# A change to a kernel

A Trainium2 kernel in raw Bass. Each change is traced through the code before it is run; then its result is given, and at the end why.

## The inputs

The reference program's inputs, by name, type and shape:

~~~text
L0_attn_a_x: float32 [2, 512, 256]
L0_attn_a_w_qkv: float32 [5120, 256]
L0_attn_a_w_o: float32 [256, 2048]
L0_attn_a_q_norm_w: float32 [128]
L0_attn_a_q_norm_b: float32 [128]
L0_attn_a_k_norm_w: float32 [128]
L0_attn_a_k_norm_b: float32 [128]
L0_attn_b_Wq: bfloat16 [256, 256]
L0_attn_b_bq: bfloat16 [256]
L0_attn_b_Wk: bfloat16 [256, 64]
L0_attn_b_bk: bfloat16 [64]
L0_attn_b_Wv: bfloat16 [256, 64]
L0_attn_b_bv: bfloat16 [64]
L0_attn_b_Wo: bfloat16 [256, 256]
L0_ffn_router_w: float32 [64, 256]
L0_ffn_router_bias: float32 [64]
L0_ffn_gate_w: float32 [64, 64, 256]
L0_ffn_up_w: float32 [64, 64, 256]
L0_ffn_down_w: float32 [64, 256, 64]
L0_ffn_sh_gate_w: float32 [2, 256, 256]
L0_ffn_sh_up_w: float32 [2, 256, 256]
L0_ffn_sh_down_w: float32 [2, 256, 256]
~~~

## The kernel

This version passes the check below. Parts that the changes do not touch are left out, as marked.

~~~python
from contextlib import ExitStack
import numpy as np
import concourse.bass as bass
from concourse import mybir
F32 = mybir.dt.float32
BF16 = mybir.dt.bfloat16
U32 = mybir.dt.uint32
ACT = mybir.ActivationFunctionType
ALU = mybir.AluOpType
AX = mybir.AxisListType.X
ds = bass.ds
P = 128
B, S, D = 2, 512, 256
N = B * S
NT = N // P
ST = S // P
KT = D // P
LN_EPS, HEAD_EPS = 1e-5, 1e-6
H, KV, HD = 16, 4, 128
REP = H // KV
QC, KC = REP * HD, HD
COLS = QC + 2 * KC + QC
BH, BKV, BD = 16, 4, 16
BCOLS = (BH + 2 * BKV) * BD
SPLITS = 8
E, TOPK, F, CAP, SF = 64, 4, 64, 32, 512
SLOTS = E * CAP
EG = P // CAP
GROUPS = E // EG
LOW = 16300
ROUTE = 38
FT = SF // P
SCORE_AT = [2 * S - P, 2 * S, S, 0]
TURNED_AT = [0, S, 2 * S, 2 * S - P]
WIDE = 2 * S + 2 * P
IN_BANK = [[3], [2, 0], [1]]
NB = len(IN_BANK)
def program(nc, t, out, upto=4):
    with ExitStack() as ctx:
        def sb(name, shape, dt=F32, stack=ctx):
            return stack.enter_context(nc.sbuf_tensor(name, shape, dt))
        def sem(name):
            return ctx.enter_context(nc.semaphore(name))
        ps = ctx.enter_context(nc.psum_tensor("ps", [P, 8, 512], F32))
        wide = ps[:, 4:7, :].rearrange("p a b -> p (a b)")
# ... lines 46 to 48 left out
        ident = sb("ident", [P, P])
        identb = sb("identb", [P, P], BF16)
        maskb = sb("maskb", [P, P], BF16)
# ... lines 52 to 57 left out
        negmax = sb("negmax", [P, 2, ST])
        rinv = sb("rinv", [P, ST])
# ... lines 60 to 70 left out
        ma = sb("ma", [P, REP + 1, HD], F32, in_a)
        mb = sb("mb", [P, REP + 1, HD], F32, in_a)
# ... lines 73 to 79 left out
        qT = sb("qT", [P, 2, REP, S], F32, in_a)
        kT = sb("kT", [P, 2, S], F32, in_a)
        vA = sb("vA", [P, 2, ST, HD], F32, in_a)
        gate = sb("gate", [P, 2, ST, REP, HD], F32, in_a)
        pT = sb("pT", [P, WIDE], F32, in_a)
        probs = sb("probs", [P, WIDE], F32, in_a)
        oA = sb("oA", [P, ST, HD], F32, in_a)
# ... lines 87 to 127 left out
        QK = (BH + BKV) * BD
# ... lines 129 to 148 left out
        xg_dram = nc.dram_tensor("xg_rows", [SLOTS, D], F32).ap()
        y_dram = nc.dram_tensor("y_rows", [SLOTS, D], F32).ap()
# ... lines 151 to 166 left out
        kv_mm = sem("kv_mm")
# ... lines 168 to 170 left out
        v_done = sem("v_done")
# ... lines 172 to 176 left out
        rotA_done = sem("rotA_done")
        rotB_done = sem("rotB_done")
        rope_done = sem("rope_done")
        qk_turned = sem("qk_turned")
        qkT_done = sem("qkT_done")
        s_mm = sem("s_mm")
        max_done = sem("max_done")
        exp_done = sem("exp_done")
        p_turned = sem("p_turned")
        pT_done = sem("pT_done")
        pv_mm = sem("pv_mm")
        rinv_done = sem("rinv_done")
        o_done = sem("o_done")
        o_turned = sem("o_turned")
        oT_done = sem("oT_done")
# ... lines 192 to 250 left out
        TILES, HEADS = 2 * KV * ST, 2 * KV * REP
        LAST = HEADS + REP + 1
        def steps(eng, body):
            first = REP + 2
            for s in range(first):
                body(s, s)
            with eng.Fori(0, KV - 1) as i:
                for c in range(8):
                    body(i * 8 + (first + c), first + c, i)
            for s in range(first + 8 * (KV - 1), LAST):
                body(s, s)
        def small_steps(eng, b, body):
            for u in range(6):
                body(b * BH + u, u)
            with eng.Fori(0, BKV - 2) as i:
                for c in range(4):
                    body(i * 4 + (b * BH + 6 + c), 6 + c, i)
            for u in range(BH - 2, BH + 2):
                body(b * BH + u, u)
        def bank_set(u):
            first = 4 * (u % 2)
            return ps[:, first:first + NB, :].rearrange("p a b -> p (a b)")
        def key_head(r, i):
            return r // 4 if i is None else i + r // 4
        def group_of(r, i):
            return r // 8 if i is None else i + r // 8
        block = ctx.enter_context(nc.Block())
        @block.sync
        def _(sp):
            sp.dma_start(x[:, 0:ST, :], t["x"][0].rearrange("(n p) d -> p n d", p=P)).then_inc(ld_x[0], 16)
            sp.dma_start(x[:, ST:NT, :], t["x"][1].rearrange("(n p) d -> p n d", p=P)).then_inc(ld_x[1], 16)
            sp.dma_start(ident[:], t["ident"]).then_inc(ld_const, 16)
            sp.dma_start(cosf[:], t["cosf"]).then_inc(ld_const, 16)
            sp.dma_start(sinf[:], t["sinf"]).then_inc(ld_const, 16)
            sp.dma_start(nvec[:], t["nvec"]).then_inc(ld_const, 16)
            sp.dma_start(identb[:], t["identb"]).then_inc(ld_const, 16)
            sp.dma_start(maskb[:], t["maskb"]).then_inc(ld_const, 16)
            for g in range(KV):
                if g >= 2:
# ... lines 290 to 293 left out
            if upto >= 2:
                sp.wait_ge(oT_done, HEADS)
                for tile, name in ((wsg, "w_sgate"), (wsu, "w_sup"), (wsd, "w_sdown"), (wr, "w_router"),
                                   (rbias, "rbias"), (iota, "iota"), (parity, "parity"), (tri, "tri"), (ones, "ones")):
# ... lines 298 to 306 left out
            def small_heads():
                pass
            def experts(l):
                sp.wait_ge(rows_out, (l + 1) * TOPK * NT * 16)
                sp.wait_ge(sh_h, (l + 1) * 8)
                sp.dma_start(xg[:], xg_dram.rearrange("(g p) d -> p g d", p=P)).then_inc(xg_in, 16)
                for g in range(GROUPS):
                    sp.wait_ge(yg_done, l * GROUPS + g + 1)
                    sp.dma_start(y_dram[g * P:(g + 1) * P, :], yg[:, g % 2]).then_inc(y_out[g % 2], 16)
# ... lines 316 to 325 left out
        def _(pool):
            pool.memset(half[:], -0.5).then_inc(half_ready, 1)
            pool.wait_ge(half_ready, 1)
            def layernorm(r):
                pool.wait_ge(ln_var, r + 1)
                pool.tensor_tensor(ln_rs[:], ln_ve[:], half[:, 0:NT], ALU.pow).then_inc(ln_rstd, 1)
            layernorm(0)
            def step(s, r, i=None):
                if r < TILES:
# ... lines 335 to 340 left out
                    if r >= 1:
                        pool.wait_ge(rope_done, s)
                    pool.tensor_tensor(ma[:, 0:REP], nq[:, 0:REP], rotA[:, 0, n:n + 1].broadcast_to([P, REP, HD]),
                                       ALU.mult).then_inc(rotA_done, 1)
                    pool.tensor_tensor(ma[:, REP], nq[:, REP], rotA[:, 1, n], ALU.mult).then_inc(rotA_done, 1)
            pool.wait_ge(tab_ready, 1)
            steps(pool, step)
            def small_heads():
                layernorm(2)
                pool.memset(bv[:], 0.0).then_inc(bv_zero, 1)
                for b in range(B):
                    for n in range(ST):
                        m = b * ST + n
                        pool.wait_ge(b_qkv, m + 1)
                        if b == 0 and n == 0:
                            pool.wait_ge(ld_b, 3 * 16)
                        if b > 0 and n == 0:
                            pool.wait_ge(b_pv, b * BKV)
                        if n > 0:
                            pool.wait_ge(b_step, m * 5)
                        for c, (a, z) in enumerate(((0, BH), (BH, BH + BKV))):
                            heads = lambda v: v[:, a * BD:z * BD].rearrange("p (h d) -> p h d", d=BD)
                            pool.tensor_tensor(heads(bt1), heads(bqkv[:]), bcos[:, n, c:c + 1].broadcast_to([P, z - a, BD]),
                                               ALU.mult).then_inc(b_cosp, 1)
            def experts(l):
                def hidden(c):
                    pool.wait_ge(sh_act, l * 8 + c + 1)
                    pool.wait_ge(sh_up, l * 8 + c + 1)
                    at = hsh[:, c % FT, (c // FT) * S:(c // FT + 1) * S]
                    pool.tensor_tensor(at, at, hup[:, c], ALU.mult).then_inc(sh_h, 1)
                if l == 0:
                    pool.wait_ge(wo_mm, NT)
                    pool.memset(xg[:], 0.0).then_inc(zero_ready, 1)
                if l == 0 and upto >= 3:
                    pool.dma_start(wb[:], t["w_bqkv"]).then_inc(ld_bw, 16)
                    pool.dma_start(wob[:], t["w_bo"]).then_inc(ld_bw, 16)
# ... lines 377 to 381 left out
                for n in range(NT):
                    for j in range(TOPK):
                        pool.indirect_dma_start(
                            out=xg_dram, out_offset=bass.IndirectOffsetOnAxis(ap=slot_to[:, j, n:n + 1], axis=0),
                            in_=xn[:, n], in_offset=None, bounds_check=SLOTS - 1, oob_is_err=False).then_inc(rows_out, 16)
                for c in range(4, 8):
                    hidden(c)
# ... lines 389 to 391 left out
                for n in range(NT):
                    if n >= 2 or l > 0:
                        pool.wait_ge(x_added, 2 * l * NT + NT + n - 1)
                    for j in range(TOPK):
                        pool.indirect_dma_start(
                            out=gath[:, n % 2, j], out_offset=None, in_=y_dram,
                            in_offset=bass.IndirectOffsetOnAxis(ap=slot_of[:, j, n:n + 1], axis=0),
                            bounds_check=SLOTS - 1, oob_is_err=False).then_inc(rows_in[n % 2], 16)
            if upto >= 2:
                experts(0)
            if upto >= 3:
                small_heads()
            if upto >= 4:
                experts(1)
        @block.scalar
        def _(act):
            def xnT_copies(r):
                for c in range(NT // 2):
                    act.wait_ge(xn_turned, r * NT + 2 * c + 2)
                    nc.scalar.copy(xnT[:, :, c * 2 * P:(c + 1) * 2 * P].rearrange("p k (n q) -> p n k q", n=2),
                                   ps[:, c, :].rearrange("p (n k q) -> p n k q", n=2, k=KT)).then_inc(xnT_ready, 1)
            xnT_copies(0)
            for c in range(2):
                act.wait_ge(tab_turned, c + 1)
                nc.scalar.copy(biasT[:, c], ps[:, 4 + c, :]).then_inc(tab_ready, 1)
            def step(s, r, i=None):
                if r < TILES:
                    st, n = (r // ST) % 2, r % ST
                    act.wait_ge(head_rs, s + 1)
                    if r >= 1:
                        act.wait_ge(rope_done, s)
                    for h in range(REP + 1):
                        src = ps[:, 0, h * HD:(h + 1) * HD] if h < REP else ps[:, 1, 0:HD]
                        nc.scalar.activation(nq[:, h], src, ACT.Identity, bias=hnm[:, h:h + 1],
                                             scale=hrs[:, h:h + 1]).then_inc(norm_done, 1)
                    act.wait_ge(kv_mm, s + 1)
                    if r >= REP + 1:
                        act.wait_ge(pv_mm, s - REP)
                    nc.scalar.copy(vA[:, st, n], ps[:, 1, KC:2 * KC]).then_inc(v_done, 1)
                if r >= REP and r < LAST - 1:
                    k = s - REP
                    kp = r % 2
                    if r >= REP + 1:
                        act.wait_ge(p_turned, k)
                    for bank, tiles in enumerate(IN_BANK):
                        act.wait_ge(max_done, k * NB + bank + 1)
                        for i4 in tiles:
                            at = SCORE_AT[i4]
                            op = nc.scalar.activation(probs[:, at:at + (i4 + 1) * P], wide[:, at:at + (i4 + 1) * P],
                                                      ACT.Exp, bias=negmax[:, kp, i4:i4 + 1],
                                                      accum_out=sums[:, kp, i4:i4 + 1])
                        op.then_inc(exp_done, 1)
                if r < TILES:
                    act.wait_ge(gate_mm, s + 1)
                    if r >= REP + 1:
                        act.wait_ge(o_done, (s - REP) * ST)
                    nc.scalar.activation(gate[:, st, n].rearrange("p h d -> p (h d)"), ps[:, 2, :], ACT.Tanh,
                                         scale=0.5).then_inc(gate_done, 1)
                if r >= REP + 1:
                    k5 = r - REP - 1
                    act.wait_ge(o_turned, s - REP)
                    g = group_of(k5, i)
                    dst = oT[:, ds(g * REP + k5 % REP, 1), (k5 // REP) % 2, :] if i is not None else \
                        oT[:, g * REP + k5 % REP:g * REP + k5 % REP + 1, (k5 // REP) % 2, :]
                    nc.scalar.copy(dst.rearrange("p a b -> p (a b)"), ps[:, 3, :]).then_inc(oT_done, 1)
                if r >= REP and r < LAST - 1:
                    act.wait_ge(p_turned, s - REP + 1)
                    for a, b in ((0, S), (S, 2 * S), (2 * S, WIDE)):
                        nc.scalar.copy(pT[:, a:b], wide[:, a:b]).then_inc(pT_done, 1)
            steps(act, step)
            def small_heads():
                xnT_copies(2)
                act.wait_ge(bv_zero, 1)
                def step(s, r, i=None):
                    if r < BH:
                        if r >= 2:
                            act.wait_ge(b_pturned, s - 1)
                        kp = r % 2
                        banks = bank_set(r)
                        for bank, tiles in enumerate(IN_BANK):
                            act.wait_ge(b_max, s * NB + bank + 1)
                            for i4 in tiles:
                                at = SCORE_AT[i4]
                                op = nc.scalar.activation(bp[:, kp, at:at + (i4 + 1) * P], banks[:, at:at + (i4 + 1) * P],
                                                          ACT.Exp, bias=negmax[:, kp, i4:i4 + 1],
                                                          accum_out=sums[:, kp, i4:i4 + 1])
                            op.then_inc(b_exp, 1)
                    if 1 <= r <= BH:
                        act.wait_ge(b_pturned, s)
                        banks = bank_set(r - 1)
                        for a, z in ((0, S), (S, 2 * S), (2 * S, WIDE)):
                            nc.scalar.copy(bpT[:, (r - 1) % 4, a:z], banks[:, a:z]).then_inc(b_pT, 1)
                    if r >= 5 and (r - 2) % 4 == 3:
                        g = key_head(r - 5, i)
                        act.wait_ge(b_pv, g + (b * BKV + 1))
                        dst = boT[:, g] if i is None else boT[:, ds(g, 1)].rearrange("p a b -> p (a b)")
                        nc.scalar.copy(dst, ps[:, 3, :]).then_inc(b_oT, 1)
                for b in range(B):
                    for n in range(ST):
                        m = b * ST + n
                        act.wait_ge(b_qkv, m + 1)
                        nc.scalar.copy(bv[:, n, :, 0:BD], bqkv[:, QK:].rearrange("p (h d) -> p h d", d=BD)).then_inc(b_v, 1)
                        act.wait_ge(b_parts, m + 1)
                        if m > 0:
                            act.wait_ge(b_turned, m)
                        for part, v in enumerate((bp1, bp2, br2)):
                            w = 3 if part < 2 else 2
                            qv = v[:, 0:BH * BD].rearrange("p (h d) -> p h d", d=BD).unsqueeze(2)
                            kv = v[:, BH * BD:].rearrange("p (h d) -> p h d", d=BD).unsqueeze(2)
                            nc.scalar.copy(bqs[:, :, 3 * part:3 * part + w], qv.broadcast_to([P, BH, w, BD])).then_inc(b_stack, 1)
                            nc.scalar.copy(bks[:, :, part::3], kv.broadcast_to([P, BKV, w, BD])).then_inc(b_stack, 1)
                    small_steps(act, b, step)
            def experts(l):
# ... lines 505 to 507 left out
                for c in range(8):
# ... lines 509 to 511 left out
                    act.wait_ge(sh_mm, (l * 8 + c + 1) * 2)
                    if l == 0 and c == 0:
                        act.wait_ge(xg_zeroed, 16)
                    nc.scalar.copy(hup[:, c], ps[:, 2 + c % 2, :]).then_inc(sh_up, 1)
                for g in range(GROUPS + 1):
                    if g < GROUPS:
                        u = l * GROUPS + g
                        act.wait_ge(xg_turned, u + 1)
                        nc.scalar.copy(xgT[:, g % 2].rearrange("p k s -> p (k s)"),
                                       ps[:, g % 2, 0:KT * P]).then_inc(xgT_done, 1)
                        act.wait_ge(gu_mm, u + 1)
# ... lines 523 to 525 left out
                    if g >= 1:
                        u = l * GROUPS + g - 1
                        act.wait_ge(hg_turned, u + 1)
                        nc.scalar.copy(hgT[:, (g - 1) % 2], ps[:, 4 + (g - 1) % 2, 0:P]).then_inc(hgT_done, 1)
            if upto >= 2:
                experts(0)
# ... lines 532 to 536 left out
        def _(dve):
            def layernorm(r):
# ... lines 539 to 547 left out
                dve.wait_ge(ln_aggr, (r + 1) * NT)
                dve.tensor_scalar(ln_ve[:], ln_mv[:, :, 1], LN_EPS, None, ALU.add).then_inc(ln_var, 1)
                dve.wait_ge(ln_rstd, r + 1)
                for n in range(NT):
# ... lines 552 to 554 left out
            dve.wait_ge(ld_const, 6 * 16)
            dve.tensor_scalar(nvec[:, 0:2], nvec[:, 0:2], HD ** -0.5, None, ALU.mult).then_inc(tab_step, 1)
            dve.wait_ge(tab_step, 1)
            def over_tiles(v, swapped=False):
                v = v.rearrange("p (a b) -> p a b", a=2)
                v = v[:, ::-1, :] if swapped else v
                return v.unsqueeze(1).broadcast_to([P, ST, 2, HD // 2])
            halves = lambda a: a.rearrange("p n (a b) -> p n a b", a=2)
            done = 1
            for c in range(2):
                w, b = nvec[:, 2 * c], nvec[:, 2 * c + 1]
                dve.tensor_tensor(halves(rotA[:, c]), halves(cosf[:]), over_tiles(w), ALU.mult).then_inc(tab_step, 1)
                dve.tensor_tensor(halves(rotB[:, c]), halves(sinf[:]), over_tiles(w, True), ALU.mult).then_inc(tab_step, 1)
                if c == 1:
                    dve.wait_ge(tab_turned, 1)
                ta, tb = gate[:, 0, 0], gate[:, 0, 1]
                dve.tensor_tensor(halves(ta), halves(cosf[:]), over_tiles(b), ALU.mult).then_inc(tab_step, 1)
                dve.tensor_tensor(halves(tb), halves(sinf[:]), over_tiles(b, True), ALU.mult).then_inc(tab_step, 1)
                done += 4
                dve.wait_ge(tab_step, done)
                dve.tensor_tensor(ta, ta, tb, ALU.add).then_inc(tab_step, 1)
                done += 1
            def step(s, r, i=None):
                if 1 <= r <= TILES:
                    m = r - 1
                    st, n = (m // ST) % 2, m % ST
                    if r == 1:
                        dve.wait_ge(tab_ready, 2)
                    dve.wait_ge(qk_turned, s)
                    dve.tensor_tensor(qT[:, st, :, n * P:(n + 1) * P], ps[:, 3, :].rearrange("p (h q) -> p h q", h=REP),
                                      biasT[:, 0:1, n * P:(n + 1) * P].broadcast_to([P, REP, P]), ALU.add).then_inc(qkT_done, 1)
                    dve.tensor_tensor(kT[:, st, n * P:(n + 1) * P], ps[:, 2, 0:P], biasT[:, 1, n * P:(n + 1) * P],
                                      ALU.add).then_inc(qkT_done, 1)
                    dve.wait_ge(gate_done, s)
                    g = gate[:, st, n].rearrange("p h d -> p (h d)")
                    dve.tensor_scalar(g, g, 0.5, 0.5, ALU.mult, ALU.add).then_inc(gate_half, 1)
                if r < TILES:
                    n = r % ST
                    J = REP + 1
                    dve.wait_ge(q_mm, s + 1)
                    for h in range(J):
                        if h == REP:
                            dve.wait_ge(kv_mm, s + 1)
                        src = ps[:, 0, h * HD:(h + 1) * HD] if h < REP else ps[:, 1, 0:HD]
                        dve.bn_stats(hst[:, h], src).then_inc(st_step, 1)
                    dve.wait_ge(st_step, s * 2 * J + J)
                    dve.tensor_copy(hgo[:], hst[:, 0, 0:1])
                    for h in range(J):
                        dve.bn_aggr(hmv[:, h], hst[:, h]).then_inc(st_step, 1)
                    dve.wait_ge(st_step, (s + 1) * 2 * J)
                    dve.tensor_scalar(hve[:], hmv[:, :, 1], HEAD_EPS, None, ALU.add).then_inc(st_done, 1)
                    dve.tensor_scalar(hneg[:], hmv[:, :, 0], -1.0, None, ALU.mult).then_inc(st_done, 1)
                    dve.wait_ge(norm_done, (s + 1) * J)
                    swapped = lambda a: a.rearrange("p h (a b) -> p h a b", a=2)[:, :, ::-1, :]
                    plain = lambda a: a.rearrange("p h (a b) -> p h a b", a=2)
                    dve.tensor_tensor(plain(mb[:, 0:REP]), swapped(nq[:, 0:REP]),
                                      plain(rotB[:, 0, n:n + 1]).broadcast_to([P, REP, 2, HD // 2]), ALU.mult).then_inc(rotB_done, 1)
                    dve.tensor_tensor(plain(mb[:, REP:J]), swapped(nq[:, REP:J]), plain(rotB[:, 1, n:n + 1]),
                                      ALU.mult).then_inc(rotB_done, 1)
                    dve.wait_ge(rotA_done, (s + 1) * 2)
                    dve.wait_ge(rotB_done, (s + 1) * 2)
                    dve.tensor_tensor(mb[:], ma[:], mb[:], ALU.add).then_inc(rope_done, 1)
                if r >= REP + 1:
                    k5 = r - REP - 1
                    st, h, kp = (k5 // REP) % 2, k5 % REP, k5 % 2
                    dve.wait_ge(exp_done, (s - REP) * NB)
                    dve.reciprocal(rinv[:], sums[:, kp]).then_inc(rinv_done, 1)
                    dve.wait_ge(pv_mm, s - REP)
                    dve.wait_ge(rinv_done, s - REP)
                    if r >= REP + 2:
                        dve.wait_ge(o_turned, s - REP - 1)
                    for i4 in range(ST):
                        dve.scalar_tensor_tensor(out=oA[:, i4], in0=ps[:, 7, i4 * HD:(i4 + 1) * HD],
                                                 scalar=rinv[:, i4:i4 + 1], in1=gate[:, st, i4, h], op0=ALU.mult,
                                                 op1=ALU.mult).then_inc(o_done, 1)
                if r >= REP and r < LAST - 1:
                    k = s - REP
                    for bank, tiles in enumerate(IN_BANK):
                        dve.wait_ge(s_mm, k * NB + bank + 1)
                        for i4 in tiles:
                            at = SCORE_AT[i4]
                            op = dve.tensor_reduce(negmax[:, r % 2, i4:i4 + 1], wide[:, at:at + (i4 + 1) * P], AX,
                                                   ALU.max, negate=True)
                        op.then_inc(max_done, 1)
            steps(dve, step)
            for n in range(NT):
                dve.wait_ge(wo_mm, n + 1)
                dve.tensor_tensor(x[:, n], x[:, n], ps[:, n % 4, 0:D], ALU.add).then_inc(x_added, 1)
            def small_heads():
                layernorm(2)
                dve.wait_ge(ld_b, 3 * 16)
                def step(s, r, i=None):
                    if r < BH:
                        banks = bank_set(r)
                        for bank, tiles in enumerate(IN_BANK):
                            dve.wait_ge(b_s, s * NB + bank + 1)
                            for i4 in tiles:
                                at = SCORE_AT[i4]
                                op = dve.tensor_reduce(negmax[:, r % 2, i4:i4 + 1], banks[:, at:at + (i4 + 1) * P], AX,
                                                       ALU.max, negate=True)
                            op.then_inc(b_max, 1)
                    if 1 <= r <= BH:
                        kp = (r - 1) % 2
                        dve.wait_ge(b_exp, s * NB)
                        if r >= 2:
                            dve.wait_ge(b_norm, (s - 1) * ST)
                        dve.reciprocal(rinv[:], sums[:, kp]).then_inc(b_rinv, 1)
                        dve.wait_ge(b_rinv, s)
                        for i4 in range(ST):
                            at = SCORE_AT[i4]
                            dve.tensor_scalar(bp[:, kp, at:at + (i4 + 1) * P], bp[:, kp, at:at + (i4 + 1) * P],
                                              rinv[:, i4:i4 + 1], None, ALU.mult).then_inc(b_norm, 1)
                    if r % 4 == 3:
                        g = key_head(r, i)
                        dve.wait_ge(b_v, b * ST + ST)
                        if r > 3 or b > 0:
                            dve.wait_ge(b_pv, g + b * BKV)
                        src = bv[:, :, g] if i is None else bv[:, :, ds(g, 1)].rearrange("p a b c -> p a (b c)")
                        dve.tensor_copy(bvc[:], src).then_inc(b_vc, 1)
                for b in range(B):
                    for n in range(ST):
                        m = b * ST + n
                        dve.wait_ge(b_mm, m + 1)
                        if m > 0:
                            dve.wait_ge(b_v, m)
                        if b > 0 and n == 0:
                            dve.wait_ge(b_pv, b * BKV)
                        dve.tensor_tensor(bqkv[:], ps[:, n % 2, 0:BCOLS], bb[:], ALU.add).then_inc(b_qkv, 1)
                        dve.wait_ge(b_qkv, m + 1)
                        for c, (a, z) in enumerate(((0, BH), (BH, BH + BKV))):
                            heads = lambda v: v[:, a * BD:z * BD].rearrange("p (h u d) -> p h u d", u=2, d=BD // 2)
                            dve.tensor_tensor(heads(bt2), heads(bqkv[:])[:, :, ::-1], bsin[:, n, c:c + 1]
# ... lines 687 to 689 left out
                        dve.wait_ge(b_step, m * 5 + 2)
                        dve.tensor_tensor(brot, bt1, bt2, ALU.add).then_inc(b_step, 1)
                        dve.wait_ge(b_step, m * 5 + 3)
                        if m > 0:
# ... lines 694 to 708 left out
                    for n in range(ST):
                        dve.wait_ge(b_wo, b * ST + n + 1)
                        at = b * ST + n
                        dve.tensor_tensor(x[:, at], x[:, at], ps[:, n % 2, 0:D], ALU.add).then_inc(x_added, 1)
            def experts(l):
                layernorm(2 * l + 1)
                done = l * ROUTE
                def link(op):
                    nonlocal done
                    done += 1
                    op.then_inc(route, 1)
                def linked():
                    dve.wait_ge(route, done)
# ... lines 722 to 728 left out
                linked()
                dve.tensor_tensor(lg[:], bank, over_e(rmax[:]), ALU.subtract).then_inc(shifted, 1)
                for n in range(NT):
                    link(dve.max(top[:, n], lb[:, n]))
# ... lines 733 to 742 left out
                linked()
                dve.tensor_tensor(chosen[:], prod[:, 0], prod[:, 1], ALU.add).then_inc(chosen_done, 1)
                dve.wait_ge(ex_done, l + 1)
                link(dve.tensor_reduce(rz[:, 0], ex[:], AX, ALU.add))
# ... lines 747 to 782 left out
                for n in range(NT):
                    dve.wait_ge(sd_mm, l * NT + n + 1)
                    dve.tensor_tensor(x[:, n], x[:, n], ps[:, 6 + n % 2, 0:D], ALU.add).then_inc(sd_add, 1)
                for g in range(GROUPS + 1):
                    if g < GROUPS:
# ... lines 788 to 800 left out
                for n in range(NT):
                    dve.wait_ge(rows_in[n % 2], (l * NT // 2 + n // 2 + 1) * TOPK * 16)
                    dve.wait_ge(sd_add, l * NT + n + 1)
                    for j in range(TOPK):
                        if j > 0:
                            dve.wait_ge(mixed, (l * NT + n) * (TOPK - 1) + j)
                        dve.scalar_tensor_tensor(out=x[:, n], in0=gath[:, n % 2, j], scalar=share[:, j, n:n + 1],
                                                 in1=x[:, n], op0=ALU.mult, op1=ALU.add) \
                            .then_inc(mixed if j < TOPK - 1 else x_added, 1)
            if upto >= 2:
                experts(0)
# ... lines 812 to 816 left out
        def _(pe):
            def turn_xn(r):
                if r == 0:
                    pe.wait_ge(ld_const, 6 * 16)
                for n in range(NT):
                    pe.wait_ge(xn_ready, r * NT + n + 1)
                    for k in range(KT):
                        at = (n % 2 * KT + k) * P
                        mm = pe.transpose(ps[:, n // 2, at:at + P], xn[:, n, k * P:(k + 1) * P], ident[:])
                    mm.then_inc(xn_turned, 1)
            turn_xn(0)
            for c in range(2):
                pe.wait_ge(tab_step, 6 + 5 * c)
                for n in range(ST):
                    mm = pe.transpose(ps[:, 4 + c, n * P:(n + 1) * P], gate[:, 0, 0, n], ident[:])
                mm.then_inc(tab_turned, 1)
            pe.wait_ge(xnT_ready, NT // 2)
            pe.wait_ge(tab_ready, 2)
            def project(dst, s, r, i, a, b):
                st, n = (r // ST) % 2, r % ST
                col = st * S + n * P
                for k in range(KT):
                    if i is None:
                        w = wq[:, (r // 8) % 2, k, a:b]
                    else:
                        w = wq[:, ds((i + r // 8) % 2, 1), k, a:b].rearrange("p a b -> p (a b)")
                    mm = pe.matmul(dst, xnT[:, k, col:col + P], w, start=(k == 0), stop=(k == KT - 1))
                return mm
            def step(s, r, i=None):
                J = REP + 1
                if 1 <= r <= TILES:
                    pe.wait_ge(rope_done, s)
                    pe.wait_ge(gate_done, s)
                    if r >= REP + 2:
                        pe.wait_ge(oT_done, s - REP - 1)
                    for h in range(REP):
                        pe.transpose(ps[:, 3, h * P:(h + 1) * P], mb[:, h], ident[:])
                    pe.transpose(ps[:, 2, 0:P], mb[:, REP], ident[:]).then_inc(qk_turned, 1)
                if r < TILES:
                    if r % 8 == 0:
                        g = group_of(r, i)
                        if i is None:
                            pe.wait_ge(ld_wq[g % 2], 16 * (g // 2 + 1))
                        else:
                            pe.wait_ge(ld_wq[1], 16 * ((i + 2) // 2))
                            pe.wait_ge(ld_wq[0], 16 * ((i + 3) // 2))
                    project(ps[:, 0, :], s, r, i, 0, QC).then_inc(q_mm, 1)
                    if r >= 1:
                        pe.wait_ge(v_done, s)
                    project(ps[:, 1, 0:2 * KC], s, r, i, QC, QC + 2 * KC).then_inc(kv_mm, 1)
                if r >= REP + 1:
                    k5 = r - REP - 1
                    st = (k5 // REP) % 2
                    pe.wait_ge(pT_done, (s - REP) * 3)
                    if r >= REP + 2:
                        pe.wait_ge(o_done, (s - REP - 1) * ST)
                    for i4 in range(ST):
                        for j in range(i4 + 1):
                            at = TURNED_AT[j] + (i4 - j) * P
                            mm = pe.matmul(ps[:, 7, i4 * HD:(i4 + 1) * HD], pT[:, at:at + P], vA[:, st, j],
                                           start=(j == 0), stop=(j == i4))
                    mm.then_inc(pv_mm, 1)
                if r >= REP and r < LAST - 1:
                    k4 = r - REP
                    st, h = (k4 // REP) % 2, k4 % REP
                    if h == 0:
                        pe.wait_ge(qkT_done, 2 * s)
                    if r >= REP + 1:
                        pe.wait_ge(pT_done, (s - REP) * 3)
                    for tiles in IN_BANK:
                        for i4 in tiles:
                            at = SCORE_AT[i4]
                            pe.matmul(wide[:, at:at + (i4 + 1) * P], qT[:, st, h, i4 * P:(i4 + 1) * P],
                                      kT[:, st, 0:(i4 + 1) * P], start=True, stop=False)
                            mm = pe.matmul(wide[:, at + i4 * P:at + (i4 + 1) * P], identb[:], maskb[:], start=False,
                                           stop=True)
                        mm.then_inc(s_mm, 1)
                if r < TILES:
                    if r >= 1:
                        pe.wait_ge(qkT_done, 2 * s)
                    project(ps[:, 2, :], s, r, i, QC + 2 * KC, COLS).then_inc(gate_mm, 1)
                if r >= REP + 1:
                    pe.wait_ge(o_done, (s - REP) * ST)
                    if r <= TILES:
                        pe.wait_ge(qkT_done, 2 * s)
                    else:
                        pe.wait_ge(oT_done, s - REP - 1)
                    for i4 in range(ST):
                        mm = pe.transpose(ps[:, 3, i4 * P:(i4 + 1) * P], oA[:, i4], ident[:])
                    mm.then_inc(o_turned, 1)
                if r >= REP and r < LAST - 1:
                    pe.wait_ge(exp_done, (s - REP + 1) * NB)
                    for i4 in range(ST):
                        for j in range(i4 + 1):
                            src = SCORE_AT[i4] + j * P
                            at = TURNED_AT[j] + (i4 - j) * P
                            mm = pe.transpose(wide[:, at:at + P], probs[:, src:src + P], ident[:])
                    mm.then_inc(p_turned, 1)
            steps(pe, step)
            pe.wait_ge(oT_done, HEADS)
            pe.wait_ge(ld_wo, 16)
            for n in range(NT):
                if n >= 4:
                    pe.wait_ge(x_added, n - 3)
                for h in range(H):
                    mm = pe.matmul(ps[:, n % 4, 0:D], oT[:, h, n // ST, (n % ST) * P:(n % ST + 1) * P], wo[:, h],
                                   start=(h == 0), stop=(h == H - 1))
                mm.then_inc(wo_mm, 1)
            def small_heads():
                turn_xn(2)
                pe.wait_ge(xnT_ready, 3 * NT // 2)
                pe.wait_ge(ld_bw, 2 * 16)
                def step(s, r, i=None):
                    if r < BH:
                        if r >= 2:
                            pe.wait_ge(b_pT, (s - 1) * 3)
                        banks = bank_set(r)
                        for tiles in IN_BANK:
                            for i4 in tiles:
                                at = SCORE_AT[i4]
                                if i is None:
                                    q, k = bqT[:, r, i4 * P:(i4 + 1) * P], bkT[:, r // 4, 0:(i4 + 1) * P]
                                else:
                                    q = bqT[:, ds(i * 4 + r, 1), i4 * P:(i4 + 1) * P].rearrange("p a b -> p (a b)")
                                    k = bkT[:, ds(i + r // 4, 1), 0:(i4 + 1) * P].rearrange("p a b -> p (a b)")
                                pe.matmul(banks[:, at:at + (i4 + 1) * P], q, k, start=True, stop=False)
                                mm = pe.matmul(banks[:, at + i4 * P:at + (i4 + 1) * P], identb[:], maskb[:], start=False, stop=True)
                            mm.then_inc(b_s, 1)
                    if r >= 5 and (r - 2) % 4 == 3:
                        g = key_head(r - 5, i)
                        pe.wait_ge(b_pT, (s - 1) * 3)
# ... lines 948 to 950 left out
                        for j in range(ST):
                            for h in range(4):
                                at, w = TURNED_AT[j], S - j * P
                                mm = pe.matmul(ps[h * 32:(h + 1) * 32, 3, j * P:S], bvc[:, j], bpT[:, h, at:at + w],
                                               start=(j == 0), stop=(j == ST - 1))
                        mm.then_inc(b_pv, 1)
                    if 1 <= r <= BH:
                        pe.wait_ge(b_norm, s * ST)
                        banks = bank_set(r - 1)
                        for i4 in range(ST):
                            for j in range(i4 + 1):
                                src = SCORE_AT[i4] + j * P
                                at = TURNED_AT[j] + (i4 - j) * P
                                mm = pe.transpose(banks[:, at:at + P], bp[:, (r - 1) % 2, src:src + P], ident[:])
                        mm.then_inc(b_pturned, 1)
                for b in range(B):
# ... lines 967 to 996 left out
            def experts(l):
# ... lines 998 to 1035 left out
                for g in range(GROUPS + 2):
# ... lines 1037 to 1052 left out
                    if g >= 2:
                        q = g - 2
                        u = l * GROUPS + q
                        pe.wait_ge(hg_done, 2 * u + 2)
                        pe.transpose(ps[:, 4 + q % 2, 0:P], hg[:, q % 2].rearrange("p c f -> p (c f)"), ident[:]).then_inc(hg_turned, 1)
                        pe.wait_ge(hgT_done, u + 1)
                        if q >= 2:
# ... lines 1060 to 1070 left out
def constants():
# ... lines 1072 to 1083 left out
    return {
        "b_cos": for_both(np.concatenate([bc, bc], 1)),
        "b_sin": for_both(np.concatenate([-bs, bs], 1)),
        "iota": np.tile(np.arange(E, dtype=f), (P, 1)),
# ... lines 1088 to 1127 left out
def kernel(**inputs):
    import concourse.bacc as bacc
    from concourse.bass_utils import run_bass_kernel_spmd
    nc = bacc.Bacc("TRN2", target_bir_lowering=False, num_devices=1)
    arrays = {n: np.ascontiguousarray(a) for n, a in {**laid_out(inputs), **constants()}.items()}
    t = {n: nc.dram_tensor(f"in_{n}", a.shape, mybir.dt.from_np(a.dtype), kind="ExternalInput").ap() for n, a in arrays.items()}
    out = nc.dram_tensor("out_x", (B, S, D), F32, kind="ExternalOutput").ap()
    program(nc, t, out)
    got = run_bass_kernel_spmd(nc, [{f"in_{n}": a for n, a in arrays.items()}], core_ids=[0])
    return got.results[0]["out_x"]
~~~

## The check

Each version is built for the chip and then run in the instruction-level simulator with its race detector on. The run must end, and the outputs must be finite and agree with the reference within bounds. A version can fail by a data race, a semaphore race, a deadlock, NaN or inf, wrong values, a read of memory that it has not written, or a refusal by the build. The simulator fills memory that was never written with NaN and refuses most reads of bytes that still belong to an earlier tile.

## Change 1, to the kernel above

~~~diff
--- before.py
+++ after.py
@@ -424,10 +424,6 @@
                         src = ps[:, 0, h * HD:(h + 1) * HD] if h < REP else ps[:, 1, 0:HD]
                         nc.scalar.activation(nq[:, h], src, ACT.Identity, bias=hnm[:, h:h + 1],
                                              scale=hrs[:, h:h + 1]).then_inc(norm_done, 1)
-                    act.wait_ge(kv_mm, s + 1)
-                    if r >= REP + 1:
-                        act.wait_ge(pv_mm, s - REP)
-                    nc.scalar.copy(vA[:, st, n], ps[:, 1, KC:2 * KC]).then_inc(v_done, 1)
                 if r >= REP and r < LAST - 1:
                     k = s - REP
                     kp = r % 2
@@ -442,22 +438,26 @@
                                                       accum_out=sums[:, kp, i4:i4 + 1])
                         op.then_inc(exp_done, 1)
                 if r < TILES:
+                    act.wait_ge(kv_mm, s + 1)
+                    if r >= REP + 1:
+                        act.wait_ge(pv_mm, s - REP)
+                    nc.scalar.copy(vA[:, st, n], ps[:, 1, KC:2 * KC]).then_inc(v_done, 1)
                     act.wait_ge(gate_mm, s + 1)
                     if r >= REP + 1:
                         act.wait_ge(o_done, (s - REP) * ST)
                     nc.scalar.activation(gate[:, st, n].rearrange("p h d -> p (h d)"), ps[:, 2, :], ACT.Tanh,
                                          scale=0.5).then_inc(gate_done, 1)
+                if r >= REP and r < LAST - 1:
+                    act.wait_ge(p_turned, s - REP + 1)
+                    for a, b in ((0, S), (S, 2 * S), (2 * S, WIDE)):
+                        nc.scalar.copy(pT[:, a:b], wide[:, a:b]).then_inc(pT_done, 1)
                 if r >= REP + 1:
                     k5 = r - REP - 1
                     act.wait_ge(o_turned, s - REP)
                     g = group_of(k5, i)
                     dst = oT[:, ds(g * REP + k5 % REP, 1), (k5 // REP) % 2, :] if i is not None else \
                         oT[:, g * REP + k5 % REP:g * REP + k5 % REP + 1, (k5 // REP) % 2, :]
-                    nc.scalar.copy(dst.rearrange("p a b -> p (a b)"), ps[:, 3, :]).then_inc(oT_done, 1)
-                if r >= REP and r < LAST - 1:
-                    act.wait_ge(p_turned, s - REP + 1)
-                    for a, b in ((0, S), (S, 2 * S), (2 * S, WIDE)):
-                        nc.scalar.copy(pT[:, a:b], wide[:, a:b]).then_inc(pT_done, 1)
+                    nc.scalar.copy(dst.rearrange("p a b -> p (a b)"), ps[:, 7, :]).then_inc(oT_done, 1)
             steps(act, step)
             def small_heads():
                 xnT_copies(2)
@@ -604,6 +604,16 @@
                     dve.wait_ge(st_step, (s + 1) * 2 * J)
                     dve.tensor_scalar(hve[:], hmv[:, :, 1], HEAD_EPS, None, ALU.add).then_inc(st_done, 1)
                     dve.tensor_scalar(hneg[:], hmv[:, :, 0], -1.0, None, ALU.mult).then_inc(st_done, 1)
+                if r >= REP and r < LAST - 1:
+                    k = s - REP
+                    for bank, tiles in enumerate(IN_BANK):
+                        dve.wait_ge(s_mm, k * NB + bank + 1)
+                        for i4 in tiles:
+                            at = SCORE_AT[i4]
+                            op = dve.tensor_reduce(negmax[:, r % 2, i4:i4 + 1], wide[:, at:at + (i4 + 1) * P], AX,
+                                                   ALU.max, negate=True)
+                        op.then_inc(max_done, 1)
+                if r < TILES:
                     dve.wait_ge(norm_done, (s + 1) * J)
                     swapped = lambda a: a.rearrange("p h (a b) -> p h a b", a=2)[:, :, ::-1, :]
                     plain = lambda a: a.rearrange("p h (a b) -> p h a b", a=2)
@@ -611,13 +621,12 @@
                                       plain(rotB[:, 0, n:n + 1]).broadcast_to([P, REP, 2, HD // 2]), ALU.mult).then_inc(rotB_done, 1)
                     dve.tensor_tensor(plain(mb[:, REP:J]), swapped(nq[:, REP:J]), plain(rotB[:, 1, n:n + 1]),
                                       ALU.mult).then_inc(rotB_done, 1)
-                    dve.wait_ge(rotA_done, (s + 1) * 2)
-                    dve.wait_ge(rotB_done, (s + 1) * 2)
-                    dve.tensor_tensor(mb[:], ma[:], mb[:], ALU.add).then_inc(rope_done, 1)
                 if r >= REP + 1:
                     k5 = r - REP - 1
                     st, h, kp = (k5 // REP) % 2, k5 % REP, k5 % 2
                     dve.wait_ge(exp_done, (s - REP) * NB)
+                    if r >= REP + 2:
+                        dve.wait_ge(o_done, (s - REP - 1) * ST)
                     dve.reciprocal(rinv[:], sums[:, kp]).then_inc(rinv_done, 1)
                     dve.wait_ge(pv_mm, s - REP)
                     dve.wait_ge(rinv_done, s - REP)
@@ -627,15 +636,10 @@
                         dve.scalar_tensor_tensor(out=oA[:, i4], in0=ps[:, 7, i4 * HD:(i4 + 1) * HD],
                                                  scalar=rinv[:, i4:i4 + 1], in1=gate[:, st, i4, h], op0=ALU.mult,
                                                  op1=ALU.mult).then_inc(o_done, 1)
-                if r >= REP and r < LAST - 1:
-                    k = s - REP
-                    for bank, tiles in enumerate(IN_BANK):
-                        dve.wait_ge(s_mm, k * NB + bank + 1)
-                        for i4 in tiles:
-                            at = SCORE_AT[i4]
-                            op = dve.tensor_reduce(negmax[:, r % 2, i4:i4 + 1], wide[:, at:at + (i4 + 1) * P], AX,
-                                                   ALU.max, negate=True)
-                        op.then_inc(max_done, 1)
+                if r < TILES:
+                    dve.wait_ge(rotA_done, (s + 1) * 2)
+                    dve.wait_ge(rotB_done, (s + 1) * 2)
+                    dve.tensor_tensor(mb[:], ma[:], mb[:], ALU.add).then_inc(rope_done, 1)
             steps(dve, step)
             for n in range(NT):
                 dve.wait_ge(wo_mm, n + 1)
@@ -847,8 +851,8 @@
                 if 1 <= r <= TILES:
                     pe.wait_ge(rope_done, s)
                     pe.wait_ge(gate_done, s)
-                    if r >= REP + 2:
-                        pe.wait_ge(oT_done, s - REP - 1)
+                    if r >= 2:
+                        pe.wait_ge(qkT_done, 2 * s - 2)
                     for h in range(REP):
                         pe.transpose(ps[:, 3, h * P:(h + 1) * P], mb[:, h], ident[:])
                     pe.transpose(ps[:, 2, 0:P], mb[:, REP], ident[:]).then_inc(qk_turned, 1)
@@ -864,26 +868,14 @@
                     if r >= 1:
                         pe.wait_ge(v_done, s)
                     project(ps[:, 1, 0:2 * KC], s, r, i, QC, QC + 2 * KC).then_inc(kv_mm, 1)
-                if r >= REP + 1:
-                    k5 = r - REP - 1
-                    st = (k5 // REP) % 2
-                    pe.wait_ge(pT_done, (s - REP) * 3)
-                    if r >= REP + 2:
-                        pe.wait_ge(o_done, (s - REP - 1) * ST)
-                    for i4 in range(ST):
-                        for j in range(i4 + 1):
-                            at = TURNED_AT[j] + (i4 - j) * P
-                            mm = pe.matmul(ps[:, 7, i4 * HD:(i4 + 1) * HD], pT[:, at:at + P], vA[:, st, j],
-                                           start=(j == 0), stop=(j == i4))
-                    mm.then_inc(pv_mm, 1)
                 if r >= REP and r < LAST - 1:
                     k4 = r - REP
                     st, h = (k4 // REP) % 2, k4 % REP
                     if h == 0:
                         pe.wait_ge(qkT_done, 2 * s)
-                    if r >= REP + 1:
-                        pe.wait_ge(pT_done, (s - REP) * 3)
-                    for tiles in IN_BANK:
+                    for bank, tiles in enumerate(IN_BANK):
+                        if r >= REP + 1:
+                            pe.wait_ge(pT_done, (s - REP - 1) * 3 + bank + 1)
                         for i4 in tiles:
                             at = SCORE_AT[i4]
                             pe.matmul(wide[:, at:at + (i4 + 1) * P], qT[:, st, h, i4 * P:(i4 + 1) * P],
@@ -891,19 +883,22 @@
                             mm = pe.matmul(wide[:, at + i4 * P:at + (i4 + 1) * P], identb[:], maskb[:], start=False,
                                            stop=True)
                         mm.then_inc(s_mm, 1)
+                if r >= REP + 1:
+                    k5 = r - REP - 1
+                    st = (k5 // REP) % 2
+                    pe.wait_ge(pT_done, (s - REP) * 3)
+                    if r >= REP + 2:
+                        pe.wait_ge(oT_done, s - REP - 1)
+                    for i4 in range(ST):
+                        for j in range(i4 + 1):
+                            at = TURNED_AT[j] + (i4 - j) * P
+                            mm = pe.matmul(ps[:, 7, i4 * HD:(i4 + 1) * HD], pT[:, at:at + P], vA[:, st, j],
+                                           start=(j == 0), stop=(j == i4))
+                    mm.then_inc(pv_mm, 1)
                 if r < TILES:
                     if r >= 1:
                         pe.wait_ge(qkT_done, 2 * s)
                     project(ps[:, 2, :], s, r, i, QC + 2 * KC, COLS).then_inc(gate_mm, 1)
-                if r >= REP + 1:
-                    pe.wait_ge(o_done, (s - REP) * ST)
-                    if r <= TILES:
-                        pe.wait_ge(qkT_done, 2 * s)
-                    else:
-                        pe.wait_ge(oT_done, s - REP - 1)
-                    for i4 in range(ST):
-                        mm = pe.transpose(ps[:, 3, i4 * P:(i4 + 1) * P], oA[:, i4], ident[:])
-                    mm.then_inc(o_turned, 1)
                 if r >= REP and r < LAST - 1:
                     pe.wait_ge(exp_done, (s - REP + 1) * NB)
                     for i4 in range(ST):
@@ -912,6 +907,11 @@
                             at = TURNED_AT[j] + (i4 - j) * P
                             mm = pe.transpose(wide[:, at:at + P], probs[:, src:src + P], ident[:])
                     mm.then_inc(p_turned, 1)
+                if r >= REP + 1:
+                    pe.wait_ge(o_done, (s - REP) * ST)
+                    for i4 in range(ST):
+                        mm = pe.transpose(ps[:, 7, i4 * P:(i4 + 1) * P], oA[:, i4], ident[:])
+                    mm.then_inc(o_turned, 1)
             steps(pe, step)
             pe.wait_ge(oT_done, HEADS)
             pe.wait_ge(ld_wo, 16)
~~~

### Trace

1. Diff in order.
 - ACT: the `vA` copy (bank 1, `v_done`) moves behind the exponentials. The `pT` copies (banks 4-6) move ahead of the `oT` copy, which now reads bank 7 instead of bank 3.
 - DVE: the max over `wide` moves up between `st_done` and `norm_done`. The rope add (`rope_done`) moves to the end. A wait on `o_done` is added before `reciprocal`.
 - PE, head of step: `oT_done` is replaced by `qkT_done, 2*s-2`.
 - PE, rest: scores run before PV, with a `pT_done` wait per bank. PV waits `oT_done` instead of `o_done`. The `oA` transposes go last, into bank 7, without the `qkT_done`/`oT_done` waits.
 Constants: TILES = HEADS = 32, REP = 4, LAST = 37. The steps are 0-5, 6-29 in the loop, and 30-36.

2. Can the new orders lock? At step 6, PE's first block needs `rope_done` 6, `gate_done` 6 and `qkT_done` 10.
 - `rope_done` 6 ends DVE's step 5, behind `pv_mm` 1. PV at step 5 needs `pT_done` 3, made by ACT in step 4.
 - `gate_done` 6 needs `gate_mm` 6 and `o_done` 4, both made in step 5. The latter needs only `pv_mm` 1, `exp_done` 3 and DVE's own earlier work.
 - PE's scores at step 6 need `pT_done` 4, 5, 6, made by ACT in step 5 after PE's `p_turned` 2. That in turn needs `exp_done` 6, behind `max_done` 6 and `s_mm` 6, all step 5.
 - DVE's max at step 6 therefore needs nothing later than PE's scores of step 6.
 - PE's last block needs `o_done` 8 from DVE step 6, which asks for `pv_mm` 2 (issued earlier in PE's step 6) and `o_turned` 1.
 - ACT's last block then gets `o_turned` 2.
 Every edge points backward, and loop step 14 has the same offsets.

3. Does the tail lock? At step 32 the tile parts are gone except PE's first block and DVE's qkT block. Scores at 32 have h = 0 and wait `qkT_done` 64, made by DVE's first block. At step 36, PV waits `pT_done` 96 and `oT_done` 31. ACT made 3*32 = 96 copies through step 35 and 31 `oT` copies through step 35. `o_turned` 32 and `oT_done` 32 follow. No cycle.

4. Bank 7 now has four uses per step. Can PV of step r overwrite what ACT still copies? `pe.wait_ge(oT_done, s - REP - 1)` at r = 6 asks for 1, the copy of step 5. At r = 5 the bank has no earlier user in these steps. Do the transposes overwrite what DVE reads? They follow `o_done, (s - REP) * ST`: 4 at r = 5, all four products. PV's removed `o_done` wait is covered because PE already waited for that value in its last block one step earlier. DVE and ACT never read the bank together, since `o_turned` follows `o_done`.
 The transpose clears written-bits, but each PV region opens with start at j = 0 and finishes before the next region opens. No accumulation group spans the transposes.

5. Banks 2 and 3. Bank 3 is written only by the `mb[:, h]` transposes and read only by DVE. At r = 2, `qkT_done` 2 covers both adds of step 1. Bank 2 needs Tanh finished, closed by `gate_done, s`, and the gate projection still waits `qkT_done, 2*s`. After the steps, output projections enter banks 0-3 behind `oT_done` 32.

6. Banks 4-6 with the finer wait. IN_BANK tile 3 lies at 0-511; tiles 2 and 0 at 512-895 and 896-1023; tile 1 at 1024-1279. The copies are 0-511, 512-1023 and 1024-1279. At r = 5, bank index 0 waits `pT_done` 1, index 1 waits 2, index 2 waits 3; the same index always names the same bank. PE may write bank 4 while ACT reads bank 5, and the Trainium skill's PSUM page confines a collision to one bank and quadrant. DVE's max follows `s_mm` of its bank and ACT's exp follows that bank's `max_done`.

7. `negmax[:, r % 2]`: the max formerly ran after `exp_done, (s-REP)*NB` in its own step. Is ACT's read from two steps earlier still ordered? At r = 6 the slot was read by the exp of step 4, and DVE at step 5 waited `exp_done` 3, exactly those. At r = 35, step 34 waited 90, covering k = 29, step 33. Held.

8. `sums[:, r % 2]` at step 7 was last read by `reciprocal` in step 6. ACT waits `rope_done` 7, which follows DVE's wait on `rinv_done`. From r = 32 that wait is absent, but `max_done` of step r comes after DVE's own `rinv_done` wait in step r-1. Ordered.

9. `rinv`: the max and its waits no longer sit between the products and the next `reciprocal`. The added `o_done, (s-REP-1)*ST` (4 at r = 6) orders the overwrite against the previous products. `rinv_done` still guards the read.

10. `vA`: tile 8's copy overwrites slot st 0, n 0, last used by head 3's PV at step 8; `pv_mm` 4 is that PV. Bank 1 is rewritten after `v_done, s`. The last V tile, 31, is first needed by head 28 at step 33, and PE passed `gate_done` 32 in step 32, later on ACT than that copy. ACT is strict FIFO, so the reader is covered.
 Gate: Tanh for tile 8 waits `o_done` 16, covering heads 0-3, made at step 8. The halved gate of tile 3 (step 4) is read at step 5, with DVE waits on its own later increments (`st_step`) between. For tile 31, halved at step 32, the `rinv_done` wait of step 32 lies between.

11. `mb`, `ma`, `nq` with the later rope add. DVE's rotB writes follow `qk_turned, s`, so PE has read the old `mb`. Pool writes `ma` after `rope_done, s`, and so does ACT's write of `nq`. The add still waits both products at `(s+1)*2`. Pool's head-scale lines are left out; their `hve`/`hneg` inputs keep their place ahead of `st_done`.

12. `pT`, `probs`, `oA`. ACT's `pT` write at step r follows `p_turned` of step r, which PE issues after that step's PV; matmuls complete in program order per the Trainium skill's TensorE page. `probs` is guarded by `p_turned, k`. `oA` is guarded by `o_turned, s-REP-1`.
 Buffers reused after the attention stage load behind `oT_done` 32. At step 36 this is now ACT's last act and follows all PE and DVE work. The `wq` reload waits are left out; the projections keep their relative order and increments.

13. Operands: bank 7 takes fp32 transposes of 512 columns and a ScalarE read, both legal. New waits use the same affine forms as existing ones, and each semaphore involved has a single incrementing engine.

14. Weighing: no fault found. The riskiest access is bank 7 shared by PV, products, transposes and copy; `pe.wait_ge(oT_done, s - REP - 1)` and the `o_done` wait before the transposes close it. Next is the early `negmax` write, closed by the previous step's `exp_done` wait. What remains is the unseen lines. The forecast is a pass.

Verdict before the run: it passes the check (chance of passing: 90 in 100).

### Result

The version passed the check.

## Why change 1 passed

A near version failed with a data race:

~~~text
RaceCondition: Single-core race (core 0)
WRITE(rinv) without proper synchronization with prior op READ(rinv) which is DVE instruction #924, but this WRITE is only synchronized with DVE instructions through #923.
Prior Instruction I-3187 : DVE TensorScalarPtr wait:S[o_turned]>=30 out=[dt.float32@oA_set:[[512, 128], [1, 128]]] in=[dt.float32@ps_set+3584:[[4096, 128], [1, 128]], dt.float32@rinv_set:[[4, 128], [1, 1]], dt.float32@gate_set+2304:[[4096, 128], [1, 128]]] op0=AluOpType.mult reverse0=False op1=AluOpType.mult reverse1=False apply_transpose=False is_tensor_scalar_addr=False is_scalar_tensor_tensor=True is_tensor_tensor_scan=False negate_second_output=False  update:S[o_done]++1
[cut]
~~~

From that version to this one (the hunks that bear on the fault; 4 others are left out):

~~~diff
--- before.py
+++ after.py
@@ -626,4 +626,6 @@
                     st, h, kp = (k5 // REP) % 2, k5 % REP, k5 % 2
                     dve.wait_ge(exp_done, (s - REP) * NB)
+                    if r >= REP + 2:
+                        dve.wait_ge(o_done, (s - REP - 1) * ST)
                     dve.reciprocal(rinv[:], sums[:, kp]).then_inc(rinv_done, 1)
                     dve.wait_ge(pv_mm, s - REP)
~~~

The easiest place to break is DVE's `reciprocal(rinv[:], sums[:, kp])` at the last step, 36. It overwrites scalars that the four products of step 35 read. In the kernel before the change, the max of step 35 stood after those products. The chain `max_done` → ACT's exponentials → `exp_done` 96 therefore carried their completion to the next `reciprocal`.

The change puts that max before the products, so `exp_done` 96 no longer covers them. The added `dve.wait_ge(o_done, (s - REP - 1) * ST)` asks for 31 * 4 = 124, exactly the products of steps 5 to 35.

The near version lacks this line. Its message names READ(rinv) by #924, which carries `S[o_turned]>=30`, hence s = 35. Offsets `ps_set+3584` and `gate_set+2304` fit bank 7 and st 1, i4 0, h 2, the first product for k5 = 30. Synchronization only through #923 is likely that step's `reciprocal`, covered by `rinv_done`.

In steps 6 to 35 another line also orders the pair. The max waits `s_mm`, and PE issued those scores after its own `o_done` wait in the previous step's last block. Step 36 has no max.

The demand for a semaphore between two DVE instructions comes from the message. Whether this write-after-read would harm a chip is not run, and the Trainium skill's VectorE page measures only read-after-write.

The trace in hindsight. The forecast was right. Step 9 decided it: it found the unguarded overwrite of `rinv` and the added wait that closes it.

Its reason is partly false: "the max and its waits no longer sit between the products and the next `reciprocal`". Through step 35 the next step's max, with its `s_mm` waits, does sit between them. Only step 36 has none. What changed is that the max of the same step no longer follows the products, so `exp_done` ceased to cover them. The trace tested 4 at r = 6, where the wait is redundant, and not 124 at r = 36, where it decides.

Step 14 ranked bank 7 and `negmax` as the riskiest and left `rinv` out. The pass settles the open doubt about left-out lines, for the simulator only.

To carry over. When a reduction is moved ahead of same-engine readers of a scratch tile, check which semaphore chain through it ordered the next overwrite of that tile, and test the final step, where the moved block no longer runs.
